# A change to a kernel

A Trainium2 kernel in raw Bass. Each change is traced through the code before it is run; then its result is given, and at the end why.

## The inputs

The reference program's inputs, by name, type and shape:

~~~text
x: float32 [16, 256, 96, 96]
L0_conv_prototypes: float32 [1, 16, 256]
L0_conv_pos_embed: float32 [1, 256, 64, 64]
L0_conv_q_w: float32 [256, 256]
L0_conv_q_b: float32 [256]
L0_conv_k_w: float32 [256, 256]
L0_conv_k_b: float32 [256]
L0_conv_v_w: float32 [256, 256]
L0_conv_v_b: float32 [256]
L0_conv_out_w: float32 [256, 256]
L0_conv_out_b: float32 [256]
L0_conv_dw_w: float32 [256, 1, 3, 3]
L0_conv_bn_g: float32 [256]
L0_conv_bn_b: float32 [256]
L0_conv_bn_mean: float32 [256]
L0_conv_bn_var: float32 [256]
L0_conv_gn_g: float32 [256]
L0_conv_gn_b: float32 [256]
~~~

## The kernel

This version passes the check below. Parts that the changes do not touch are left out, as marked.

~~~python
from contextlib import ExitStack
import numpy as np
import concourse.bass as bass
from concourse import mybir
F32 = mybir.dt.float32
F16 = mybir.dt.float16
I32 = mybir.dt.int32
ALU = mybir.AluOpType
ACT = mybir.ActivationFunctionType
AX = mybir.AxisListType.X
B, C, H, W = 16, 256, 96, 96
NP = 16
POS = 64
P = 128
HALVES = C // P
GROUP = C // 8
EPS = 1e-5
ROWS = 32
COLS = 32
BLOCKS = H // ROWS
STRIPS = W // COLS
TILES = HALVES * STRIPS
PIX = ROWS * W
RING = 2 * BLOCKS
PAIRS = B // 2
LAST = B * BLOCKS
HROWS = ROWS // 2
SPANS = [(0, HROWS, 0), (0, HROWS, 1), (HROWS, HROWS, 0), (HROWS, HROWS, 1)]
SPANS += [(kb * ROWS, ROWS, h) for kb in range(1, BLOCKS) for h in range(HALVES)]
UNITS = len(SPANS)
JT = 4
JROWS = ROWS // JT
ZROW = 3 * NP
TW = W + 4
GROUPS = [(-1, 9), (8, 8), (16, 8), (24, 7), (31, 1)]
T2G = len(GROUPS)
PROB_SCALE = 1024.0
WT_SCALE = 256.0
UNSCALE = 1.0 / (PROB_SCALE * WT_SCALE)
LOW, PLAIN = 3, 4
PASSES = 5
Q_B, K_B, V_B, OUT_B, BN_G, BN_B, BN_MEAN, BN_VAR, GN_G, GN_B = range(10)
def build(nc, x, params, dw, qw, kwT, vwT, owT, protoT, pos, ident, group_mean, out):
    ctx = ExitStack()
    with ctx:
        def sb(name, shape, dt=F32):
            return ctx.enter_context(nc.sbuf_tensor(name, shape, dt))
        def sem(name):
            return ctx.enter_context(nc.semaphore(name))
        ring = sb("ring", [P, RING * HALVES * PIX])
        T = sb("T", [P, 2, ROWS + 1, TW], F16)
        Tlow = sb("Tlow", [3 * NP, 2, ROWS * TW], F16)
        Z = sb("Z", [W, (H + 3) * ZROW], F16)
        L0 = sb("L0", [P, BLOCKS, JROWS * W])
        Ls = sb("Ls", [P, JROWS * W])
        E = sb("E", [W, ROWS, NP])
        G = sb("G", [P, 2, ROWS * COLS])
# ... lines 58 to 61 left out
        gmat = sb("gmat", [P, P])
        par = sb("par", [P, 10, HALVES])
        dws = sb("dws", [P, HALVES, 9])
        pT = sb("pT", [P, HALVES, NP])
        vT = sb("vT", [P, HALVES, NP])
        mx = sb("mx", [W, ROWS])
        rs = sb("rs", [W, 2, ROWS])
        ystat = sb("ystat", [P, 2, HALVES, BLOCKS * STRIPS])
        tot = sb("tot", [P, 2, HALVES])
        gst = sb("gst", [P, 2, HALVES])
        aff = sb("aff", [P, 5, HALVES])
        neghalf = sb("neghalf", [P, HALVES])
        gs = sb("gs", [P, HALVES])
        gb = sb("gb", [P, HALVES])
        osc = sb("osc", [P, HALVES])
        bnw = sb("bnw", [P, 3, HALVES])
        mag = sb("mag", [P, 4, HALVES])
        l0c = sb("l0c", [P, 1])
        SL = HALVES * PIX
        posS = ring[:, 4 * SL:4 * SL + HALVES * POS * POS].rearrange("p (h y x) -> p h y x", h=HALVES, x=POS)
        spare = ring[:, 3 * SL:4 * SL]
        narrow = spare[:, 0:BLOCKS * JROWS * POS].rearrange("p (b y x) -> p b y x", b=BLOCKS, x=POS)
        sixth = spare[:, 2048:2048 + JROWS * POS].rearrange("p (y x) -> p y x", x=POS)
        half = spare[:, 3072:3072 + JROWS * POS // 2].rearrange("p (y x) -> p y x", x=POS // 2)
# ... lines 86 to 90 left out
        Wf = G[:, 0, 0:HALVES * PASSES * P // 2].bitcast(F16).rearrange(
            "p (h q s n) -> p h q s n", h=HALVES, q=PASSES, n=NP)
        CW = G[:, 1, 0:HALVES * 10 * NP].rearrange("p (h t n) -> p h t n", h=HALVES, n=NP)
        Whi = G[:, 1, 320:480].bitcast(F16).rearrange("p (h t n) -> p h t n", h=HALVES, n=NP)
        Wlo = G[:, 1, 480:640].bitcast(F16).rearrange("p (h t n) -> p h t n", h=HALVES, n=NP)
        conv_ps = ctx.enter_context(nc.psum_tensor("conv_ps", [P, 2, 2, 512], F32))
        out_ps = ctx.enter_context(nc.psum_tensor("out_ps", [P, 2, 512], F32))
        lg_ps = ctx.enter_context(nc.psum_tensor("lg_ps", [P, 512], F32))
        tr_ps = ctx.enter_context(nc.psum_tensor("tr_ps", [P, 512], F32))
        tr16 = tr_ps[:, :].bitcast(F16)
        pos_ps = [conv_ps[:, 1, 0, :], conv_ps[:, 1, 1, :], out_ps[:, 0, :]]
        small_in, weights_in, pos_in = sem("small_in"), sem("weights_in"), sem("pos_in")
        x_in = [[sem(f"x_in{k}a")] * 2 for k in range(RING)]
        for k in (0, BLOCKS):
            x_in[k] = [x_in[k][0], sem(f"x_in{k}b")]
        stored = [sem(f"stored{k}") for k in range(2 * UNITS)]
        pe_setup, vec_setup, act_setup, pool_setup = sem("pe_setup"), sem("vec_setup"), sem("act_setup"), sem("pool_setup")
        vec_step, pool_step = sem("vec_step"), sem("pool_step")
        conv_done, out_done = sem("conv_done"), sem("out_done")
        gelu_done = sem("gelu_done")
        out_added, y_done = sem("out_added"), sem("y_done")
        lg_done, lg_copied = sem("lg_done"), sem("lg_copied")
        t1_done, max_done, sub_done = sem("t1_done"), sem("max_done"), sem("sub_done")
        exp_done, soft_step, probs_ready = sem("exp_done"), sem("soft_step"), sem("probs_ready")
        t2_done, t2_copied = sem("t2_done"), sem("t2_copied")
        low_in = [[sem(f"low_in{k}{c}") for c in "ab"] for k in range(2)]
        sq_done = sem("sq_done")
        tot_done, group_done, group_copied = sem("tot_done"), sem("group_done"), sem("group_copied")
        norm_done = sem("norm_done")
        PE_KV, PE_A, PE_POS, PE_WT = 1, 2, 3, 3 + BLOCKS
        VEC_KV, VEC_A, VEC_WF, VEC_WT, VEC_L0 = range(1, 6)
        def until(eng, semaphore, value):
            if not isinstance(value, int) or value > 0:
                eng.wait_ge(semaphore, value)
        def halves(k):
            return ring[:, k * SL:(k + 1) * SL].rearrange("p (h y x) -> p h y x", h=HALVES, x=W)
        def place(j, u):
            r0, n, h = SPANS[u]
            return halves(j * BLOCKS + r0 // ROWS)[:, h, r0 % ROWS:r0 % ROWS + n, :].rearrange("p y x -> p (y x)")
        def passes(eng, body):
            body(0)
            with eng.Fori(1, PAIRS - 1) as i:
                body(i)
            body(PAIRS - 1)
        def fronted(t):
            return not isinstance(t, int) or t < LAST
        block = ctx.enter_context(nc.Block())
        @block.sync
        def _(sp):
            def unit(dram, b, u):
                r0, n, h = SPANS[u]
                return dram[b, h * P:(h + 1) * P, r0:r0 + n, :].rearrange("c y x -> c (y x)")
            def load(b, j, u):
                r0 = SPANS[u][0]
                arrived = x_in[j * BLOCKS + r0 // ROWS][r0 % ROWS // HROWS]
                sp.dma_start(place(j, u), unit(x, b, u)).then_inc(arrived, 16)
            sp.dma_start(par[:, :, :], params).then_inc(small_in, 16)
            sp.dma_start(pT[:, :, :], protoT.rearrange("(h p) n -> p h n", p=P)).then_inc(small_in, 16)
            for dst, src in ((kwS, kwT), (vwS, vwT), (qwS, qw), (owS, owT)):
                sp.dma_start(dst, src.rearrange("(h p) n -> p h n", p=P)).then_inc(weights_in, 16)
            sp.dma_start(dws[:, :, :], dw).then_inc(small_in, 16)
            sp.dma_start(idf[:, :], ident).then_inc(small_in, 16)
            sp.dma_start(gmat[:, :], group_mean).then_inc(small_in, 16)
            sp.dma_start(posS.rearrange("p h y x -> p h (y x)"), pos.rearrange("(h p) n -> p h n", p=P)).then_inc(pos_in, 16)
            for u in range(UNITS):
                load(0, 0, u)
            sp.wait_ge(vec_setup, VEC_L0)
            for u in range(UNITS):
                load(1, 1, u)
            ORDER = [("store", 0), ("store", 1), ("load", 0), ("load", 1), ("store", 2), ("store", 3), ("load", 2)]
            for u in range(4, UNITS):
                ORDER += [("store", u), ("load", u - 1)]
            ORDER += [("load", UNITS - 1)]
            def store_and_reload(i, j, reload):
                for what, u in ORDER:
                    if what == "store":
                        until(sp, norm_done, UNITS * (2 * i + j) + u + 1)
                        sp.dma_start(unit(out, 2 * i + j, u), place(j, u)).then_inc(stored[j * UNITS + u], 16)
                    elif reload:
                        until(sp, stored[j * UNITS + u], 16 * (i + 1))
                        load(2 * i + j + 2, j, u)
            store_and_reload(0, 0, True)
            with sp.Fori(1, PAIRS - 1) as i:
                store_and_reload(i - 1, 1, True)
                store_and_reload(i, 0, True)
            store_and_reload(PAIRS - 2, 1, True)
            store_and_reload(PAIRS - 1, 0, False)
            store_and_reload(PAIRS - 1, 1, False)
            for u in range(2 * UNITS):
                sp.wait_ge(stored[u], 16 * PAIRS)
        @block.gpsimd
        def _(pool):
            nc.gpsimd.memset(K32, 0.0)
            nc.gpsimd.memset(A32[:, :, :], 0.0)
            nc.gpsimd.memset(Wf, 0.0)
            nc.gpsimd.memset(neghalf[:, :], -0.5).then_inc(pool_setup, 1)
            nc.gpsimd.memset(Z[:, 0:2 * ZROW], 0.0)
            nc.gpsimd.memset(Z[:, (H + 2) * ZROW:(H + 3) * ZROW], 0.0)
            for k in range(2):
                nc.gpsimd.memset(T[:, k, :, 0:2], 0.0)
                nc.gpsimd.memset(T[:, k, :, TW - 2:TW], 0.0)
            pool.wait_ge(small_in, 80)
            nc.gpsimd.tensor_scalar(bnw[:, 0, :], par[:, BN_VAR, :], EPS, None, ALU.add).then_inc(pool_step, 1)
            pool.wait_ge(pool_step, 1)
            pool.wait_ge(pool_setup, 1)
            nc.gpsimd.tensor_tensor(bnw[:, 1, :], bnw[:, 0, :], neghalf[:, :], ALU.pow).then_inc(pool_step, 1)
            pool.wait_ge(pool_step, 2)
            nc.gpsimd.tensor_tensor(bnw[:, 2, :], bnw[:, 1, :], par[:, BN_G, :], ALU.mult).then_inc(pool_setup, 1)
            def normalise(b, j):
                until(pool, group_copied, b + 1)
                mean, msq = gst[:, 0, :], gst[:, 1, :]
                def step(n, inst):
                    pool.drain()
                step(0, nc.gpsimd.tensor_tensor(aff[:, 0, :], mean, mean, ALU.mult))
                step(1, nc.gpsimd.tensor_tensor(aff[:, 0, :], msq, aff[:, 0, :], ALU.subtract))
                step(2, nc.gpsimd.tensor_scalar(aff[:, 0, :], aff[:, 0, :], 0.0, EPS, ALU.max, ALU.add))
                step(3, nc.gpsimd.tensor_tensor(aff[:, 1, :], aff[:, 0, :], neghalf[:, :], ALU.pow))
                step(4, nc.gpsimd.tensor_tensor(aff[:, 2, :], aff[:, 1, :], par[:, GN_G, :], ALU.mult))
                step(5, nc.gpsimd.tensor_tensor(aff[:, 3, :], aff[:, 2, :], mean, ALU.mult))
                step(6, nc.gpsimd.tensor_tensor(aff[:, 4, :], par[:, GN_B, :], aff[:, 3, :], ALU.subtract))
                for u in range(UNITS):
                    h = SPANS[u][2]
                    at_u = place(j, u)
                    nc.gpsimd.tensor_scalar(at_u, at_u, aff[:, 2, h:h + 1], aff[:, 4, h:h + 1],
                                            ALU.mult, ALU.add).then_inc(norm_done, 1)
            normalise(0, 0)
            with pool.Fori(1, PAIRS - 1) as i:
                normalise(2 * i - 1, 1)
                normalise(2 * i, 0)
            for b in (B - 3, B - 2, B - 1):
                normalise(b, b % 2)
        @block.tensor
        def _(pe):
            small = conv_ps[:, 0, 0, :]
            pe.wait_ge(small_in, 80)
            pe.wait_ge(weights_in, 64)
            for n, w in enumerate((kwS, vwS)):
                for dh in range(HALVES):
                    for ch in range(HALVES):
                        last = nc.tensor.matmul(small[:, (2 * n + dh) * NP:(2 * n + dh + 1) * NP],
                                                w[:, ch, dh * P:(dh + 1) * P], pT[:, ch, :],
                                                start=ch == 0, stop=ch == HALVES - 1)
            last.then_inc(pe_setup, 1)
            pe.wait_ge(vec_setup, VEC_KV)
            second = conv_ps[:, 0, 1, :]
            for n, (w, r) in enumerate(((qwS, K32), (owS, vT))):
# ... lines 237 to 245 left out
            TAPS = [[(0, 5 / 6), (-1, 1 / 6)], [(0, 1 / 2), (1, 1 / 2)], [(1, 5 / 6), (2, 1 / 6)]]
            SCALED = {1 / 6: 0, 5 / 6: 1, 1 / 2: 2}
            def resized_rows(kb, g, j):
                first = kb * ROWS + g * HROWS + j * (JROWS // 2)
                for phase in range(3):
                    ys = [y for y in range(first, first + JROWS // 2) if y % 3 == phase]
                    terms = [(ys, [min(max(2 * (y // 3) + d, 0), POS - 1) for y in ys], scale, ch)
                             for d, scale in TAPS[phase] for ch in range(HALVES)]
                    for n, (ys, src, scale, ch) in enumerate(terms):
                        step = src[1] - src[0] if len(src) > 1 else 1
                        yield (slice(ys[0] - first + g * 4, ys[-1] - first + g * 4 + 1, 3), slice(src[0], src[-1] + 1, step),
                               SCALED[scale], ch, n == 0, n == len(terms) - 1)
            pe.wait_ge(vec_setup, VEC_A)
            pe.wait_ge(pos_in, 16)
            for kb in range(BLOCKS):
                for g in range(2):
# ... lines 262 to 266 left out
                last.then_inc(pe_setup, 1)
            pe.wait_ge(vec_setup, VEC_WF)
            for h in range(HALVES):
                turned = conv_ps[:, 0, h, :].bitcast(F16)
# ... lines 271 to 274 left out
            def logits(m, pair, k, g):
                until(pe, x_in[k][g], 32 * (pair + 1))
                until(pe, sub_done, 2 * m + g)
                xs = halves(k)
                for ch in range(HALVES):
                    for j in range(JT):
                        r0 = g * HROWS + j * (JROWS // 2)
                        last = nc.tensor.matmul(lg_ps[32 * j:32 * j + 32, 0:JROWS // 2 * W], A32[:, ch, 0:32],
                                                xs[:, ch, r0:r0 + JROWS // 2, :],
                                                start=ch == 0, stop=ch == HALVES - 1)
                last.then_inc(lg_done, 1)
            def turn_logits(m, g):
                until(pe, lg_copied, 2 * m + g + 1)
                for i in range(JROWS // 2):
                    r = g * (JROWS // 2) + i
                    last = nc.tensor.transpose(lg_ps[0:W, i * P:(i + 1) * P], Ls[:, r * W:(r + 1) * W], idf[:, :])
                last.then_inc(t1_done, 1)
            def turn_probs(t, kb, g):
                if g == T2G - 1 and kb < BLOCKS - 1:
                    until(pe, probs_ready, t + 2)
                elif g == 0:
                    until(pe, probs_ready, t + 1)
                until(pe, t2_copied, T2G * t + g)
                first, rows = GROUPS[g]
                for r in range(rows):
                    at = (kb * ROWS + first + r + 1) * ZROW + NP
                    last = nc.tensor.transpose(tr16[:, r * W:(r + 1) * W], Z[:, at:at + P], idh[0:W, 0:W])
                last.then_inc(t2_done, 1)
            def group_means(b):
                until(pe, tot_done, b + 1)
                nc.tensor.matmul(tr_ps[:, 0:2 * HALVES], gmat[:, :], tot[:, :, :].rearrange("p a h -> p (a h)"),
                                 start=True, stop=True).then_inc(group_done, 1)
            def conv_half(i, k, n, row_half):
                h, s = divmod(n, STRIPS)
                y0 = row_half * HROWS
                for dx in range(3):
                    nc.tensor.matmul(conv_ps[:, n % 2, row_half, :], Wt[:, h * PASSES + dx, :],
                                     T[:, k % 2, 1 + y0:1 + y0 + HROWS, 1 + s * COLS + dx:1 + s * COLS + dx + COLS],
                                     start=dx == 0, stop=False)
                if n == 0:
                    until(pe, low_in[k % 2][row_half], 48 * (RING // 2 * i + k // 2 + 1))
                shifted = Tlow[:, k % 2, :].rearrange("p (y x) -> p y x", x=TW)
                return nc.tensor.matmul(conv_ps[:, n % 2, row_half, :], Wt[0:3 * NP, h * PASSES + LOW, :],
                                        shifted[:, y0:y0 + HROWS, 1 + s * COLS:1 + s * COLS + COLS],
                                        start=False, stop=True)
            pe.wait_ge(vec_setup, VEC_L0)
            pe.wait_ge(vec_setup, VEC_WT)
            for m in range(2):
                for g in range(2):
                    logits(m, 0, m, g)
                    turn_logits(m, g)
            pe.wait_ge(pool_setup, 2)
            for g in range(T2G):
                turn_probs(0, 0, g)
            def body(i):
                for k in range(RING):
                    t, kb, m, mk = RING * i + k, k % BLOCKS, RING * i + k + 2, (k + 2) % RING
                    image_ended = kb == 0 and not (isinstance(t, int) and t == 0)
                    for n in range(TILES):
                        h, s = divmod(n, STRIPS)
                        at = TILES * t + n
                        if n == 0:
                            until(pe, t2_copied, T2G * t + 2)
                        until(pe, gelu_done, at - 1)
                        conv_half(i, k, n, 0)
                        if n == 0 and fronted(m):
                            logits(m, i + (k + 2) // RING, mk, 0)
                        if n == 1 and fronted(m):
                            turn_logits(m, 0)
                        if n == 1 and fronted(t + 1):
                            if image_ended:
                                until(pe, group_copied, 2 * i + k // BLOCKS)
                            turn_probs(t + 1, (k + 1) % BLOCKS, 0)
                        if n == 0:
                            until(pe, t2_copied, T2G * (t + 1))
                        conv_half(i, k, n, 1).then_inc(conv_done, 1)
                        until(pe, out_added, at)
                        for row_half in range(2):
                            last = nc.tensor.matmul(
                                out_ps[:, row_half, :], Wt[:, h * PASSES + PLAIN, :],
                                T[:, k % 2, 1 + row_half * HROWS:1 + (row_half + 1) * HROWS, 2 + s * COLS:2 + s * COLS + COLS],
                                start=True, stop=True)
                        last.then_inc(out_done, 1)
                        if n == 1 and fronted(m):
                            logits(m, i + (k + 2) // RING, mk, 1)
                        if n == 2 and fronted(m):
                            turn_logits(m, 1)
                        if n == 0 and image_ended:
                            group_means(2 * i + k // BLOCKS - 1)
                        if n >= 2 and fronted(t + 1):
                            turn_probs(t + 1, (k + 1) % BLOCKS, n - 1)
            passes(pe, body)
            group_means(B - 1)
        @block.scalar
        def _(act):
            act.wait_ge(vec_setup, VEC_A)
            for kb in range(BLOCKS):
                act.wait_ge(pe_setup, PE_POS + kb)
                nc.scalar.activation(narrow[:, kb].rearrange("p y x -> p (y x)"), pos_ps[kb], ACT.Identity,
                                     bias=l0c[:, :]).then_inc(act_setup, 1)
            act.wait_ge(vec_setup, VEC_L0)
            act.wait_ge(pool_setup, 2)
            def exponent(m):
                act.wait_ge(sub_done, 2 * m + 2)
                nc.scalar.activation(E[:, :, :], E[:, :, :], ACT.Exp).then_inc(exp_done, 1)
            def copy_probs(t, buf, g):
                if g == 0:
                    until(act, out_done, TILES * (t - 1))
                act.wait_ge(t2_done, T2G * t + g + 1)
                first, rows = GROUPS[g]
                nc.scalar.activation(T[:, buf, first + 1:first + 1 + rows, 2:2 + W],
                                     tr16[:, 0:rows * W].rearrange("p (y x) -> p y x", x=W), ACT.Copy)\
                    .then_inc(t2_copied, 1)
            def shift_probs(t, buf, part):
                act.wait_ge(t2_copied, T2G * t + 2 * (part + 1))
                flat = T[2 * NP:3 * NP, buf, :, :].rearrange("p y x -> p (y x)")
                n = HROWS * TW
                for dx in range(3):
                    act.dma_start(Tlow[dx * NP:(dx + 1) * NP, buf, part * n:(part + 1) * n],
                                  flat[:, part * n + dx:(part + 1) * n + dx]).then_inc(low_in[buf][part], 16)
            def square(k, n, at):
                h, s = divmod(n, STRIPS)
                act.wait_ge(y_done, at + 1)
                c = (k % BLOCKS) * STRIPS + s
                nc.scalar.activation(G[:, n % 2, :].rearrange("p (y x) -> p y x", x=COLS),
                                     halves(k)[:, h, :, s * COLS:(s + 1) * COLS], ACT.Square,
                                     accum_out=ystat[:, 1, h, c:c + 1]).then_inc(sq_done, 1)
            exponent(0)
            exponent(1)
            for g in range(T2G):
                copy_probs(0, 0, g)
                if g in (1, 3):
                    shift_probs(0, 0, g // 2)
            def body(i):
                for k in range(RING):
                    t = RING * i + k
                    for n in range(TILES):
                        h, s = divmod(n, STRIPS)
                        at = TILES * t + n
                        first = isinstance(t, int) and at == 0
                        if n == 0 and not first:
                            square((k - 1) % RING, TILES - 1, at - 1)
                        if n == 3 and fronted(t + 2):
                            exponent(t + 2)
                        if n == 1 and fronted(t + 1):
                            copy_probs(t + 1, (k + 1) % 2, 0)
                        if n in (3, 5) and fronted(t + 1):
                            shift_probs(t + 1, (k + 1) % 2, n // 2 - 1)
                        act.wait_ge(conv_done, at + 1)
                        until(act, y_done, at - 1)
                        until(act, sq_done, at - 1)
                        nc.scalar.activation(G[:, n % 2, :], conv_ps[:, n % 2, :, :].rearrange("p a b -> p (a b)"),
                                             ACT.Gelu, bias=gb[:, h:h + 1], scale=gs[:, h:h + 1])\
                            .then_inc(gelu_done, 1)
                        if n >= 2 and fronted(t + 1):
                            copy_probs(t + 1, (k + 1) % 2, n - 1)
                        if n >= 1:
                            square(k, n - 1, at - 1)
            passes(act, body)
            square(RING - 1, TILES - 1, TILES * LAST - 1)
        @block.vector
        def _(dve):
            count = [0]
            def step(inst):
                count[0] += 1
                inst.then_inc(vec_step, 1)
                dve.wait_ge(vec_step, count[0])
            small = conv_ps[:, 0, 0, :]
            second = conv_ps[:, 0, 1, :]
            dve.wait_ge(small_in, 80)
            dve.wait_ge(pool_setup, 1)
            nc.vector.tensor_copy(idh[:, :], idf[:, :])
            dve.wait_ge(pe_setup, PE_KV)
            for dh in range(HALVES):
                nc.vector.tensor_scalar(K32[:, dh, :].rearrange("p (j n) -> p j n", n=32)[:, :, 0:NP],
# ... lines 450 to 453 left out
            last.then_inc(vec_setup, 1)
            dve.wait_ge(pe_setup, PE_A)
            nc.vector.tensor_copy(l0c[:, :], second[:, 64:65])
            made = second[:, 0:HALVES * NP].rearrange("p (h n) -> p h n", h=HALVES)
# ... lines 458 to 485 left out
                def fill(slot, count, src, taps, q=slice(0, 3)):
                    shape = [P, q.stop - q.start, count, NP]
                    return nc.vector.tensor_copy(Wf[:, h, q, slot:slot + count, :],
                                                 src[:, h, taps, :].unsqueeze(2).to_broadcast(shape))
# ... lines 490 to 497 left out
            last.then_inc(vec_setup, 1)
            dve.wait_ge(pool_setup, 2)
            step(nc.vector.tensor_tensor(gb[:, :], par[:, BN_MEAN, :], bnw[:, 2, :], ALU.mult))
            nc.vector.tensor_tensor(gb[:, :], par[:, BN_B, :], gb[:, :], ALU.subtract)
            step(nc.vector.tensor_tensor(gs[:, :], mag[:, 0, :], bnw[:, 2, :], ALU.mult))
            nc.vector.tensor_scalar(gs[:, :], gs[:, :], UNSCALE, None, ALU.mult)
            nc.vector.tensor_scalar(osc[:, :], mag[:, 1, :], UNSCALE, None, ALU.mult)
            dve.wait_ge(pe_setup, PE_WT)
            for h in range(HALVES):
                last = nc.vector.tensor_copy(Wt[:, h * PASSES:(h + 1) * PASSES, :].rearrange("p q c -> p (q c)"),
                                             conv_ps[:, 0, h, :].bitcast(F16)[:, 0:PASSES * P])
            last.then_inc(vec_setup, 1)
            def mix(o, whole, part, by):
                return nc.vector.scalar_tensor_tensor(out=o, in0=whole, scalar=by, in1=part, op0=ALU.mult, op1=ALU.add)
            for kb in range(BLOCKS):
                src, dst = narrow[:, kb], L0[:, kb, :].rearrange("p (y x) -> p y x", x=W)
                dve.wait_ge(act_setup, kb + 1)
                nc.vector.tensor_copy(dst[:, :, 0:1], src[:, :, 0:1])
                nc.vector.tensor_copy(dst[:, :, W - 1:W], src[:, :, POS - 1:POS])
# ... lines 517 to 523 left out
            last.then_inc(vec_setup, 1)
            dve.wait_ge(vec_setup, VEC_L0)
            HALF = JROWS // 2 * W
            def add_l0(m, kb, g):
                dve.wait_ge(lg_done, 2 * m + g + 1)
                until(dve, t1_done, 2 * m + g - 1)
                nc.vector.tensor_tensor(Ls[:, g * HALF:(g + 1) * HALF], lg_ps[:, 0:HALF],
                                        L0[:, kb, g * HALF:(g + 1) * HALF], ALU.add).then_inc(lg_copied, 1)
            def subtract_max(m, g):
                dve.wait_ge(t1_done, 2 * m + g + 1)
                lg = lg_ps[0:W, :].rearrange("x (i j n) -> x i j n", i=JROWS // 2, n=32)[:, :, :, 0:NP]
                most = mx[:, g * 16:(g + 1) * 16].rearrange("x (i j) -> x i j", j=JT)
                nc.vector.tensor_reduce(most, lg, AX, ALU.max).then_inc(max_done, 1)
                dve.wait_ge(max_done, 2 * m + g + 1)
                dst = E[:, g * HROWS:(g + 1) * HROWS, :].rearrange("x (j i) n -> x i j n", j=JT)
                nc.vector.tensor_tensor(dst, lg, most.unsqueeze(3).to_broadcast([W, JROWS // 2, JT, NP]),
                                        ALU.subtract).then_inc(sub_done, 1)
            SOFT = 5
            def chain(m, n, inst):
                inst.then_inc(soft_step, 1)
                dve.wait_ge(soft_step, SOFT * m + n + 1)
            def probabilities(m):
                dve.wait_ge(exp_done, m + 1)
                chain(m, 0, nc.vector.tensor_reduce(rs[:, 0, :], E[:, :, :], AX, ALU.add))
                chain(m, 1, nc.vector.reciprocal(rs[:, 1, :], rs[:, 0, :]))
                chain(m, 2, nc.vector.scalar_tensor_tensor(out=E[:, :, :], in0=E[:, :, :], scalar=PROB_SCALE,
                                                           in1=rs[:, 1, :].unsqueeze(2).to_broadcast([W, ROWS, NP]),
                                                           op0=ALU.mult, op1=ALU.mult))
            def split_probs(m, kb):
                r0 = 2 + kb * ROWS
                z = Z[:, r0 * ZROW:(r0 + ROWS) * ZROW].rearrange("x (y c n) -> x y c n", c=3, n=NP)
                until(dve, t2_done, T2G * (m - 2) + 1)
                chain(m, 3, nc.vector.tensor_copy(z[:, :, 0, :], E[:, :, :]))
                chain(m, 4, nc.vector.tensor_tensor(z[:, :, 1, :], E[:, :, :], z[:, :, 0, :], ALU.subtract))
                nc.vector.tensor_copy(z[:, :, 2, :], z[:, :, 0, :]).then_inc(probs_ready, 1)
            def add_out(k, n, at):
                h, s = divmod(n, STRIPS)
                dve.wait_ge(out_done, at + 1)
                v = halves(k)[:, h, :, s * COLS:(s + 1) * COLS]
                nc.vector.scalar_tensor_tensor(out=v, in0=out_ps[:, :, :].rearrange("p a (y x) -> p (a y) x", x=COLS),
                                               scalar=osc[:, h:h + 1], in1=v, op0=ALU.mult, op1=ALU.add)\
                    .then_inc(out_added, 1)
            def add_gelu(k, n, at):
                h, s = divmod(n, STRIPS)
                dve.wait_ge(gelu_done, at + 1)
                dve.wait_ge(out_added, at + 1)
                v = halves(k)[:, h, :, s * COLS:(s + 1) * COLS]
                c = (k % BLOCKS) * STRIPS + s
                nc.vector.scalar_tensor_tensor(out=v, in0=G[:, n % 2, :].rearrange("p (y x) -> p y x", x=COLS), scalar=1.0,
                                               in1=v, op0=ALU.mult, op1=ALU.add, accum_out=ystat[:, 0, h, c:c + 1])\
                    .then_inc(y_done, 1)
            def sum_image(t, b):
                dve.wait_ge(sq_done, TILES * t)
                dve.wait_ge(y_done, TILES * t)
                nc.vector.tensor_reduce(tot[:, :, :], ystat[:, :, :, :], AX, ALU.add).then_inc(tot_done, 1)
                dve.wait_ge(tot_done, b + 1)
            def take_means(b):
                dve.wait_ge(group_done, b + 1)
                until(dve, norm_done, UNITS * (b - 1) + 1)
                nc.vector.tensor_copy(gst[:, :, :].rearrange("p a h -> p (a h)"), tr_ps[:, 0:2 * HALVES])\
                    .then_inc(group_copied, 1)
            for m in range(2):
                for g in range(2):
                    add_l0(m, m, g)
                    subtract_max(m, g)
                probabilities(m)
                split_probs(m, m)
            def body(i):
                for k in range(RING):
                    t, m = RING * i + k, RING * i + k + 2
                    mb = (k + 2) % BLOCKS
                    b = 2 * i + k // BLOCKS - 1
                    image_ended = k % BLOCKS == 0 and not (isinstance(t, int) and t == 0)
                    for n in range(TILES):
                        at = TILES * t + n
                        if n == 1 and image_ended:
                            take_means(b)
                        if n == 4 and fronted(m):
                            probabilities(m)
                        if n == 5 and fronted(m):
                            split_probs(m, mb)
                        if not (n == 0 and isinstance(t, int) and t == 0):
                            add_gelu((k - (n == 0)) % RING, (n - 1) % TILES, at - 1)
                        if fronted(m):
                            if n == 0:
                                add_l0(m, mb, 0)
                            if n == 1:
                                subtract_max(m, 0)
                            if n == 2:
                                add_l0(m, mb, 1)
                            if n == 3:
                                subtract_max(m, 1)
                        if n == 0 and image_ended:
                            sum_image(t, b)
                        add_out(k, n, at)
            passes(dve, body)
            add_gelu(RING - 1, TILES - 1, TILES * LAST - 1)
            sum_image(LAST, B - 1)
            take_means(B - 1)
def kernel(**inputs):
    import concourse.bacc as bacc
    from concourse.bass_utils import run_bass_kernel_spmd
    a = {k.removeprefix("L0_conv_"): np.asarray(v) for k, v in inputs.items()}
# ... lines 627 to 643 left out
    args = [nc.dram_tensor(k, v.shape, mybir.dt.from_np(v.dtype), kind="ExternalInput").ap() for k, v in arrays.items()]
    out = nc.dram_tensor("out", (B, C, H, W), F32, kind="ExternalOutput").ap()
# ... lines 646 to 649 left out
~~~

## The check

Each version is built for the chip and then run in the instruction-level simulator with its race detector on. The run must end, and the outputs must be finite and agree with the reference within bounds. A version can fail by a data race, a semaphore race, a deadlock, NaN or inf, wrong values, a read of memory that it has not written, or a refusal by the build. The simulator fills memory that was never written with NaN and refuses most reads of bytes that still belong to an earlier tile.

## Change 1, to the kernel above

~~~diff
--- before.py
+++ after.py
@@ -71,6 +71,7 @@
         gst = sb("gst", [P, 2, HALVES])
         aff = sb("aff", [P, 5, HALVES])
         neghalf = sb("neghalf", [P, HALVES])
+        warm = sb("warm", [P, HALVES])
         gs = sb("gs", [P, HALVES])
         gb = sb("gb", [P, HALVES])
         osc = sb("osc", [P, HALVES])
@@ -98,6 +99,7 @@
         lg_ps = ctx.enter_context(nc.psum_tensor("lg_ps", [P, 512], F32))
         tr_ps = ctx.enter_context(nc.psum_tensor("tr_ps", [P, 512], F32))
         tr16 = tr_ps[:, :].bitcast(F16)
+        means_ps = tr_ps[:, 512 - 2 * HALVES:512]
         pos_ps = [conv_ps[:, 1, 0, :], conv_ps[:, 1, 1, :], out_ps[:, 0, :]]
         small_in, weights_in, pos_in = sem("small_in"), sem("weights_in"), sem("pos_in")
         x_in = [[sem(f"x_in{k}a")] * 2 for k in range(RING)]
@@ -196,7 +198,7 @@
             nc.gpsimd.tensor_tensor(bnw[:, 1, :], bnw[:, 0, :], neghalf[:, :], ALU.pow).then_inc(pool_step, 1)
             pool.wait_ge(pool_step, 2)
             nc.gpsimd.tensor_tensor(bnw[:, 2, :], bnw[:, 1, :], par[:, BN_G, :], ALU.mult).then_inc(pool_setup, 1)
-            def normalise(b, j):
+            def affine(b):
                 until(pool, group_copied, b + 1)
                 mean, msq = gst[:, 0, :], gst[:, 1, :]
                 def step(n, inst):
@@ -208,17 +210,38 @@
                 step(4, nc.gpsimd.tensor_tensor(aff[:, 2, :], aff[:, 1, :], par[:, GN_G, :], ALU.mult))
                 step(5, nc.gpsimd.tensor_tensor(aff[:, 3, :], aff[:, 2, :], mean, ALU.mult))
                 step(6, nc.gpsimd.tensor_tensor(aff[:, 4, :], par[:, GN_B, :], aff[:, 3, :], ALU.subtract))
-                for u in range(UNITS):
+            def normalise(j, units):
+                for u in units:
                     h = SPANS[u][2]
                     at_u = place(j, u)
                     nc.gpsimd.tensor_scalar(at_u, at_u, aff[:, 2, h:h + 1], aff[:, 4, h:h + 1],
                                             ALU.mult, ALU.add).then_inc(norm_done, 1)
-            normalise(0, 0)
-            with pool.Fori(1, PAIRS - 1) as i:
-                normalise(2 * i - 1, 1)
-                normalise(2 * i, 0)
-            for b in (B - 3, B - 2, B - 1):
-                normalise(b, b % 2)
+            def split_probs(m, kb):
+                r0 = 2 + kb * ROWS
+                z = Z[:, r0 * ZROW:(r0 + ROWS) * ZROW].rearrange("x (y c n) -> x y c n", c=3, n=NP)
+                until(pool, t2_done, T2G * (m - 2) + 1)
+                pool.wait_ge(soft_step, 3 * (m + 1))
+                nc.gpsimd.tensor_copy(z[:, :, 0, :], E[:, :, :])
+                pool.drain()
+                nc.gpsimd.tensor_tensor(z[:, :, 1, :], E[:, :, :], z[:, :, 0, :], ALU.subtract).then_inc(probs_ready, 1)
+                nc.gpsimd.tensor_copy(z[:, :, 2, :], z[:, :, 0, :]).then_inc(probs_ready, 1)
+            for m in range(2):
+                split_probs(m, m)
+            BEFORE = 5
+            def body(i):
+                for k in range(RING):
+                    t, m, j = RING * i + k, RING * i + k + 2, 1 - k // BLOCKS
+                    image_ended = k % BLOCKS == 0 and not (isinstance(t, int) and t == 0)
+                    if image_ended:
+                        affine(2 * i + k // BLOCKS - 1)
+                        normalise(j, range(BEFORE))
+                    if fronted(m):
+                        split_probs(m, (k + 2) % BLOCKS)
+                    if image_ended:
+                        normalise(j, range(BEFORE, UNITS))
+            passes(pool, body)
+            affine(B - 1)
+            normalise(1, range(UNITS))
         @block.tensor
         def _(pe):
             small = conv_ps[:, 0, 0, :]
@@ -291,9 +314,9 @@
                 last.then_inc(t1_done, 1)
             def turn_probs(t, kb, g):
                 if g == T2G - 1 and kb < BLOCKS - 1:
-                    until(pe, probs_ready, t + 2)
+                    until(pe, probs_ready, 2 * (t + 2))
                 elif g == 0:
-                    until(pe, probs_ready, t + 1)
+                    until(pe, probs_ready, 2 * (t + 1))
                 until(pe, t2_copied, T2G * t + g)
                 first, rows = GROUPS[g]
                 for r in range(rows):
@@ -302,7 +325,8 @@
                 last.then_inc(t2_done, 1)
             def group_means(b):
                 until(pe, tot_done, b + 1)
-                nc.tensor.matmul(tr_ps[:, 0:2 * HALVES], gmat[:, :], tot[:, :, :].rearrange("p a h -> p (a h)"),
+                until(pe, group_copied, b)
+                nc.tensor.matmul(means_ps, gmat[:, :], tot[:, :, :].rearrange("p a h -> p (a h)"),
                                  start=True, stop=True).then_inc(group_done, 1)
             def conv_half(i, k, n, row_half):
                 h, s = divmod(n, STRIPS)
@@ -324,7 +348,7 @@
                     logits(m, 0, m, g)
                     turn_logits(m, g)
             pe.wait_ge(pool_setup, 2)
-            for g in range(T2G):
+            for g in range(T2G - 1):
                 turn_probs(0, 0, g)
             def body(i):
                 for k in range(RING):
@@ -337,14 +361,14 @@
                             until(pe, t2_copied, T2G * t + 2)
                         until(pe, gelu_done, at - 1)
                         conv_half(i, k, n, 0)
+                        if n == 0:
+                            turn_probs(t, kb, T2G - 1)
                         if n == 0 and fronted(m):
                             logits(m, i + (k + 2) // RING, mk, 0)
+                        if n == 0 and fronted(t + 1):
+                            turn_probs(t + 1, (k + 1) % BLOCKS, 0)
                         if n == 1 and fronted(m):
                             turn_logits(m, 0)
-                        if n == 1 and fronted(t + 1):
-                            if image_ended:
-                                until(pe, group_copied, 2 * i + k // BLOCKS)
-                            turn_probs(t + 1, (k + 1) % BLOCKS, 0)
                         if n == 0:
                             until(pe, t2_copied, T2G * (t + 1))
                         conv_half(i, k, n, 1).then_inc(conv_done, 1)
@@ -361,8 +385,8 @@
                             turn_logits(m, 1)
                         if n == 0 and image_ended:
                             group_means(2 * i + k // BLOCKS - 1)
-                        if n >= 2 and fronted(t + 1):
-                            turn_probs(t + 1, (k + 1) % BLOCKS, n - 1)
+                        if n < 3 and fronted(t + 1):
+                            turn_probs(t + 1, (k + 1) % BLOCKS, n + 1)
             passes(pe, body)
             group_means(B - 1)
         @block.scalar
@@ -392,16 +416,16 @@
                 for dx in range(3):
                     act.dma_start(Tlow[dx * NP:(dx + 1) * NP, buf, part * n:(part + 1) * n],
                                   flat[:, part * n + dx:(part + 1) * n + dx]).then_inc(low_in[buf][part], 16)
-            def square(k, n, at):
+            def square(k, n, at, free):
                 h, s = divmod(n, STRIPS)
                 act.wait_ge(y_done, at + 1)
                 c = (k % BLOCKS) * STRIPS + s
-                nc.scalar.activation(G[:, n % 2, :].rearrange("p (y x) -> p y x", x=COLS),
+                nc.scalar.activation(G[:, free, :].rearrange("p (y x) -> p y x", x=COLS),
                                      halves(k)[:, h, :, s * COLS:(s + 1) * COLS], ACT.Square,
                                      accum_out=ystat[:, 1, h, c:c + 1]).then_inc(sq_done, 1)
             exponent(0)
             exponent(1)
-            for g in range(T2G):
+            for g in range(T2G - 1):
                 copy_probs(0, 0, g)
                 if g in (1, 3):
                     shift_probs(0, 0, g // 2)
@@ -412,26 +436,28 @@
                         h, s = divmod(n, STRIPS)
                         at = TILES * t + n
                         first = isinstance(t, int) and at == 0
+                        if n == 0:
+                            copy_probs(t, k % 2, T2G - 1)
                         if n == 0 and not first:
-                            square((k - 1) % RING, TILES - 1, at - 1)
-                        if n == 3 and fronted(t + 2):
-                            exponent(t + 2)
-                        if n == 1 and fronted(t + 1):
-                            copy_probs(t + 1, (k + 1) % 2, 0)
-                        if n in (3, 5) and fronted(t + 1):
-                            shift_probs(t + 1, (k + 1) % 2, n // 2 - 1)
+                            square((k - 1) % RING, TILES - 1, at - 1, 1)
+                        if fronted(t + 1):
+                            if n < 4:
+                                copy_probs(t + 1, (k + 1) % 2, n)
+                            if n in (2, 4):
+                                shift_probs(t + 1, (k + 1) % 2, n // 2 - 1)
                         act.wait_ge(conv_done, at + 1)
                         until(act, y_done, at - 1)
-                        until(act, sq_done, at - 1)
+                        until(act, sq_done, TILES * t + (-1, 0, 1, 2, 2, 3)[n])
                         nc.scalar.activation(G[:, n % 2, :], conv_ps[:, n % 2, :, :].rearrange("p a b -> p (a b)"),
                                              ACT.Gelu, bias=gb[:, h:h + 1], scale=gs[:, h:h + 1])\
                             .then_inc(gelu_done, 1)
-                        if n >= 2 and fronted(t + 1):
-                            copy_probs(t + 1, (k + 1) % 2, n - 1)
-                        if n >= 1:
-                            square(k, n - 1, at - 1)
+                        if n == 3 and fronted(t + 2):
+                            exponent(t + 2)
+                            nc.scalar.activation(warm[:, :], neghalf[:, :], ACT.Gelu)
+                        for done in {1: (0,), 2: (1,), 4: (2,), 5: (3, 4)}.get(n, ()):
+                            square(k, done, TILES * t + done, (n - 1) % 2)
             passes(act, body)
-            square(RING - 1, TILES - 1, TILES * LAST - 1)
+            square(RING - 1, TILES - 1, TILES * LAST - 1, 1)
         @block.vector
         def _(dve):
             count = [0]
@@ -532,30 +558,25 @@
             def subtract_max(m, g):
                 dve.wait_ge(t1_done, 2 * m + g + 1)
                 lg = lg_ps[0:W, :].rearrange("x (i j n) -> x i j n", i=JROWS // 2, n=32)[:, :, :, 0:NP]
+                until(dve, probs_ready, 2 * m)
                 most = mx[:, g * 16:(g + 1) * 16].rearrange("x (i j) -> x i j", j=JT)
                 nc.vector.tensor_reduce(most, lg, AX, ALU.max).then_inc(max_done, 1)
                 dve.wait_ge(max_done, 2 * m + g + 1)
                 dst = E[:, g * HROWS:(g + 1) * HROWS, :].rearrange("x (j i) n -> x i j n", j=JT)
                 nc.vector.tensor_tensor(dst, lg, most.unsqueeze(3).to_broadcast([W, JROWS // 2, JT, NP]),
                                         ALU.subtract).then_inc(sub_done, 1)
-            SOFT = 5
-            def chain(m, n, inst):
-                inst.then_inc(soft_step, 1)
-                dve.wait_ge(soft_step, SOFT * m + n + 1)
-            def probabilities(m):
+            SOFT = 3
+            def sum_exp(m):
                 dve.wait_ge(exp_done, m + 1)
-                chain(m, 0, nc.vector.tensor_reduce(rs[:, 0, :], E[:, :, :], AX, ALU.add))
-                chain(m, 1, nc.vector.reciprocal(rs[:, 1, :], rs[:, 0, :]))
-                chain(m, 2, nc.vector.scalar_tensor_tensor(out=E[:, :, :], in0=E[:, :, :], scalar=PROB_SCALE,
-                                                           in1=rs[:, 1, :].unsqueeze(2).to_broadcast([W, ROWS, NP]),
-                                                           op0=ALU.mult, op1=ALU.mult))
-            def split_probs(m, kb):
-                r0 = 2 + kb * ROWS
-                z = Z[:, r0 * ZROW:(r0 + ROWS) * ZROW].rearrange("x (y c n) -> x y c n", c=3, n=NP)
-                until(dve, t2_done, T2G * (m - 2) + 1)
-                chain(m, 3, nc.vector.tensor_copy(z[:, :, 0, :], E[:, :, :]))
-                chain(m, 4, nc.vector.tensor_tensor(z[:, :, 1, :], E[:, :, :], z[:, :, 0, :], ALU.subtract))
-                nc.vector.tensor_copy(z[:, :, 2, :], z[:, :, 0, :]).then_inc(probs_ready, 1)
+                nc.vector.tensor_reduce(rs[:, 0, :], E[:, :, :], AX, ALU.add).then_inc(soft_step, 1)
+            def invert_sum(m):
+                dve.wait_ge(soft_step, SOFT * m + 1)
+                nc.vector.reciprocal(rs[:, 1, :], rs[:, 0, :]).then_inc(soft_step, 1)
+            def scale_exp(m):
+                dve.wait_ge(soft_step, SOFT * m + 2)
+                nc.vector.scalar_tensor_tensor(out=E[:, :, :], in0=E[:, :, :], scalar=PROB_SCALE,
+                                               in1=rs[:, 1, :].unsqueeze(2).to_broadcast([W, ROWS, NP]),
+                                               op0=ALU.mult, op1=ALU.mult).then_inc(soft_step, 1)
             def add_out(k, n, at):
                 h, s = divmod(n, STRIPS)
                 dve.wait_ge(out_done, at + 1)
@@ -580,14 +601,15 @@
             def take_means(b):
                 dve.wait_ge(group_done, b + 1)
                 until(dve, norm_done, UNITS * (b - 1) + 1)
-                nc.vector.tensor_copy(gst[:, :, :].rearrange("p a h -> p (a h)"), tr_ps[:, 0:2 * HALVES])\
+                nc.vector.tensor_copy(gst[:, :, :].rearrange("p a h -> p (a h)"), means_ps)\
                     .then_inc(group_copied, 1)
             for m in range(2):
                 for g in range(2):
                     add_l0(m, m, g)
                     subtract_max(m, g)
-                probabilities(m)
-                split_probs(m, m)
+                sum_exp(m)
+                invert_sum(m)
+                scale_exp(m)
             def body(i):
                 for k in range(RING):
                     t, m = RING * i + k, RING * i + k + 2
@@ -598,10 +620,8 @@
                         at = TILES * t + n
                         if n == 1 and image_ended:
                             take_means(b)
-                        if n == 4 and fronted(m):
-                            probabilities(m)
                         if n == 5 and fronted(m):
-                            split_probs(m, mb)
+                            invert_sum(m)
                         if not (n == 0 and isinstance(t, int) and t == 0):
                             add_gelu((k - (n == 0)) % RING, (n - 1) % TILES, at - 1)
                         if fronted(m):
@@ -613,6 +633,10 @@
                                 add_l0(m, mb, 1)
                             if n == 3:
                                 subtract_max(m, 1)
+                            if n == 4:
+                                sum_exp(m)
+                            if n == 5:
+                                scale_exp(m)
                         if n == 0 and image_ended:
                             sum_image(t, b)
                         add_out(k, n, at)
~~~

### Trace

1. The hunks, in order.
   - `warm` is new, [P, 2] fp32.
   - `means_ps` is the last 4 fp32 columns of `tr_ps`.
   - Pool: `normalise` splits into `affine` and `normalise(j, units)`. `split_probs` moves to Pool (E, Z, `t2_done`, `soft_step`, and two `probs_ready` increments per block).
   - PE: the `probs_ready` targets double. `group_means` writes `means_ps` and waits on `group_copied`. Group 4 moves to n=0 of its own block, and group 0 of the next block also moves to n=0. The `group_copied` guard before group 0 goes. Groups 1 to 3 come at the ends of n=0, 1, 2.
   - ACT: `square` gets a `free` slot of G and a new schedule. Copies, shifts and `exponent` move, a warm Gelu is added, and there is a new tuple of `sq_done` targets.
   - DVE: a `probs_ready` wait on E. The softmax chain is cut to 3 steps and spread over n=4 and 5. `take_means` reads `means_ps`.

2. `warm`: it is written by ACT only and never read. Its input `neghalf` is set before `pool_setup` 1, and ACT waits for `pool_setup` 2. Legal, and 8 bytes per partition. `means_ps` is columns 508 to 511. The largest transpose group is 9*96 = 864 fp16, or 432 fp32 columns, so the bytes are disjoint. The bank is shared; see step 7.

3. Pool `normalise`: is the image order kept? k=0 gives b=2i-1, j=1. k=3 gives b=2i, j=0. The first is t=3 (b=0), the last in the body is b=14, and the tail does b=15 with j=1. `norm_done` rises by 5+3=8 per image, matching UNITS=8. `aff` is computed with `pool.drain()` between steps. `gst` is rewritten only after `norm_done` 8(b-1)+1, past `affine(b-1)`. This holds.

4. Pool `split_probs`: who orders E and Z?
   - It waits `soft_step` 3(m+1), the end of `scale_exp(m)`. DVE increments 3 per block: m=0 gives 3, m=1 gives 6.
   - The second instruction reads slot 0 after a drain, and so does the third.
   - The next writer of E, `subtract_max(m, g)`, waits `probs_ready` 2m, all splits through m-1.
   - Z rows of block m-3 were last read by group 0 of m-2 at the latest. `t2_done` 5(m-2)+1 covers that, since group 4 of m-3 is still issued earlier.
   - PE group 4 of block t waits 2(t+2), the split of t+1, when kb<2. For kb=2 it reads the zero row.
   - Operands are SBUF only, so Pool's lack of PSUM access does not matter.

5. Deadlock around n=0: PE runs `conv_half(0,0)`, group 4 of t, logits, then group 0 of t+1. Group 4 needs split(t+1), which Pool issues in step t-1 after at most five normalise units. Those need `take_means` at DVE n=1 of step t-1, which is already passed. ACT copies group 4 first, then squares the previous tile 5 (`y_done` 6t, from DVE n=0), then copies group 0. PE's `t2_copied` 5(t+1) is met by that first copy. Loads for block t+2 when t=3b'+1 need stores of units 0 to 4 of image b'-1, and all five come before the split. The softmax at n=4 needs `exponent` issued after gelu 3, which needs `sub_done` from DVE n=3. No cycle appears. Shifts: part 0 at n=2 needs groups 0 and 1, part 1 at n=4 needs groups 0 to 3, and both are already issued.

6. G slots on ACT, for block t with base 6t. Gelu n writes G[n%2], and `add_gelu(n)` reads it and raises `y_done` to 6t+n+1.
   - n=1: gelu 1 to G1, then square 0 into slot 0, waiting `y_done` 6t+1. Slot 0 held gelu 0, already read. Good.
   - n=2: gelu 2 to G0 waits `sq_done` 6t+1 and `y_done` 6t+1. Square 1 goes into slot 1 with `y_done` 6t+2. Good.
   - n=3: gelu 3 to G1 waits `sq_done` 6t+2 and `y_done` 6t+2. No square.
   - n=4: gelu 4 to G0 waits `y_done` 6t+3 and `sq_done` 6t+2. Then `square(k, 2, TILES * t + 2, 1)` writes slot 1 and waits only `act.wait_ge(y_done, at + 1)` = 6t+3. Slot 1 now holds gelu 3, whose reader `add_gelu(3)` raises `y_done` to 6t+4.

   Does another wait cover that reader? `conv_done` of tile 4 follows PE's tile 3 wait `out_added` 6t+3, which is `add_out(2)`, issued on DVE before `add_gelu(3)`. `exponent` waits `sub_done` 2m+2, from DVE n=3, also before `add_gelu(3)`, which is issued in n=4. The shift waits only on ACT's own copies. Nothing orders the read of G1 before the write by square 2.
   - n=5: gelu 5 to G1 waits `y_done` 6t+4 and `sq_done` 6t+3, good. Square 3 then writes slot 0 with `y_done` 6t+4, but slot 0 holds gelu 4, read at 6t+5. The same fault again. Square 4 waits 6t+5 and is fine.
   - Next n=0: square 5 into slot 1 waits 6t+6, good. Gelu 0 needs `sq_done` 6t-1, tile 4. Good.

   So in every block two scratch writes can land on gelu values not yet added. The first is in block 0.

7. The `tr_ps` bank at an image end, first at t=3. PE at n=0 transposes group 0 of t+1, later issues `group_means` and then group 1. `group_means` waits `tot_done` and `group_copied` b, neither of which covers ACT's copy of group 0 from the same bank. Earlier, the PE's last `t2_copied` wait before it was 5(t+1), with nothing newer in the bank. Now one copy may be reading. Next, `turn_probs(t+1, 1)` waits only `t2_copied` 5(t+1)+1, while DVE's `take_means` may be reading columns 508 to 511. The removed `until(pe, group_copied, ...)` was that guard. The Trainium skill's PSUM page says that two engines on one bank and quadrant collide even at disjoint columns, reads with reads included. ACT's group copies and `take_means` are likewise unordered. Disjoint bytes do not help: a bank conflict is possible here too.

8. DVE softmax: `invert_sum` waits `soft_step` 3m+1, `scale_exp` 3m+2, each on its predecessor's completion. `rs` is used only on DVE. The initial order is the same. This holds.

9. Weighing: the waits and counts of Pool, Z and E close, and no deadlock was found. The G slot reuse in step 6 is met first, in block 0 at n=4, on the detector's ordering whatever the timing. The bank conflicts of step 7 come later, at block 3. Wrong values could follow on some schedules, but the missing order comes first. The forecast is a data race on G between ACT's square 2 and DVE's `add_gelu(3)`.

Verdict before the run: it fails with a data race (chance of passing: 4 in 100).

### Result

The version failed with a data race.

~~~text
RaceCondition: Single-core race (core 0)
WRITE(G) without proper synchronization with prior op READ(G) which is DVE instruction #101, but this WRITE is only synchronized with DVE instructions through #99.
Prior Instruction I-5408 : DVE TensorScalarPtr wait:S[out_added]>=4 out=[dt.float32@ring_set+3072:[[36864, 128], [96, 32], [1, 32]], dt.float32@ystat_set+9:[[36, 128], [1, 1]]] in=[dt.float32@G_set+1024:[[2048, 128], [1, 1024]], 1, dt.float32@ring_set+3072:[[36864, 128], [96, 32], [1, 32]]] op0=AluOpType.mult reverse0=False op1=AluOpType.add reverse1=False apply_transpose=False is_tensor_scalar_addr=False is_scalar_tensor_tensor=True is_tensor_tensor_scan=False negate_second_output=False  update:S[y_done]++1
Current Instruction I-4041 : ACT Activation wait:S[y_done]>=3 out=[dt.float32@G_set+1024:[[2048, 128], [1, 1024]], dt.float32@ystat_set+20:[[36, 128], [1, 1]]] in=[dt.float32@ring_set+64:[[36864, 128], [96, 32], [1, 32]], 0, 1, 0] func=ActivationFunctionType.Square  update:S[sq_done]++1
~~~

## Trying a fix

Step 6 found this: the write is square 2, `wait:S[y_done]>=3`, at `G_set+1024`; the prior read is `add_gelu(3)`, DVE #101, covered only through #99. Square 3 repeats it, and square 4 reuses its slot without an `sq_done` wait. Step 7's bank overlap also needs waits.

~~~diff
--- before.py
+++ after.py
@@ -385,5 +385,7 @@
                             turn_logits(m, 1)
                         if n == 0 and image_ended:
+                            until(pe, t2_copied, T2G * (t + 1) + 1)
                             group_means(2 * i + k // BLOCKS - 1)
+                            until(pe, group_copied, 2 * i + k // BLOCKS)
                         if n < 3 and fronted(t + 1):
                             turn_probs(t + 1, (k + 1) % BLOCKS, n + 1)
@@ -456,4 +458,6 @@
                             nc.scalar.activation(warm[:, :], neghalf[:, :], ACT.Gelu)
                         for done in {1: (0,), 2: (1,), 4: (2,), 5: (3, 4)}.get(n, ()):
+                            act.wait_ge(y_done, TILES * t + n)
+                            until(act, sq_done, TILES * t + done)
                             square(k, done, TILES * t + done, (n - 1) % 2)
             passes(act, body)
~~~

Slot (n-1)%2 holds gelu n-1, and `y_done` 6t+n counts its reader; DVE reaches that add without any later square. The `sq_done` wait orders square 4 after square 3. On PE, ACT copies group 0 without needing the means, and `take_means` needs only work already issued, so neither new wait should close a cycle. The remaining risk is a count at a block edge or a second fault hidden behind block 0, which looks smaller than the gain. Chance of passing: 84 in 100.

The patched version passed the check.

The pass confirms the `y_done` waits: it cures the race on G. No run tested the `sq_done` wait or the two PE waits alone, and the patched version was not run on a chip. By the code, the PE waits close step 7's overlap in the loop. The patch gives up the overlap of squares 2 and 3 with the adds behind them, and of group 1's transposes with `take_means`.

## Why change 1 failed

The rule comes from the code and the message: a scratch write must be ordered after the last reader of the slot it borrows, not only after its own input. Before the change `square` wrote to `G[:, n % 2, :]`, its own tile's slot, so `act.wait_ge(y_done, at + 1)` counted that reader too.

A chip could be harmed: the engines are independent, and the Trainium skill's architecture overview calls unsynchronised access to the same memory a real hazard. A late DVE would add squares instead of Gelu values (not run).

The trace in hindsight. Step 6 decided it, and the message confirms its slot, tiles and counts. Its remark that square 4 is fine holds for the reader in `add_gelu(4)`, but it passed over square 3's write to the same slot just before, which square 4 does not wait for; no run shows whether the check requires that wait.

The first run stopped before step 7's bank conflict on `tr_ps`, and the pass does not settle it, since the patched version already had the waits. By the code it stands in the failing version: `group_means` and `take_means` share that bank with ACT's group copies without an order. The patched version waits for `t2_copied` before the means and for `group_copied` after them. Step 5's absence of a deadlock was not settled by the failing version's own run, since the race stopped it; the patched version adds only waits and ran to the end, which supports the step.

To carry over. When delayed work uses another tile's double-buffer slot as scratch, list which tile's data the slot holds at that trip and check that the write is ordered after that tile's last reader, and not only after the readiness of the tile being processed.
